# A change to a kernel

A Trainium2 kernel in raw Bass. Each change is traced through the code before it is run; then its result is given, and at the end why.

## The inputs

From the reference program:

~~~python
kernel_name = 'mk_decoder_postln_d2_seqx_r8_b80cb1'
~~~

The reference program's inputs, by name, type and shape:

~~~text
x: float32 [8, 128, 256]
ctx_2048: float32 [8, 128, 256]
L0_attn_qkv_w: float32 [768, 256]
L0_attn_qkv_b: float32 [768]
L0_attn_gate_w: float32 [256, 256]
L0_attn_gate_b: float32 [256]
L0_attn_proj_w: float32 [256, 256]
L0_attn_proj_b: float32 [256]
L0_attn_norm_w: float32 [256]
L0_xattn_ssm_kernel: float32 [16, 256]
L0_xattn_D: float32 [16]
L0_ffn_gate_weight: float32 [8, 256]
L0_ffn_gate_up_weights: float32 [8, 352, 256]
L0_ffn_down_weights: float32 [8, 256, 176]
L0_ffn_shared_gate_up: float32 [704, 256]
L0_ffn_shared_down: float32 [256, 352]
L1_attn_Wq: float32 [256, 2048]
L1_attn_bq: float32 [2048]
L1_attn_Wk: float32 [256, 128]
L1_attn_bk: float32 [128]
L1_attn_Wv: float32 [256, 128]
L1_attn_bv: float32 [128]
L1_attn_Wo: float32 [2048, 256]
L1_attn_bo: float32 [256]
L1_xattn_Wq: float32 [256, 256]
L1_xattn_Wk: float32 [256, 256]
L1_xattn_Wv: float32 [256, 256]
L1_ffn_Wr: float32 [256, 1]
L1_ffn_br: float32 [1]
L1_ffn_W1: float32 [256, 1024]
L1_ffn_b1: float32 [1024]
L1_ffn_W2: float32 [1024, 256]
L1_ffn_b2: float32 [256]
~~~

## The kernel

This version passes the check below. Parts that the changes do not touch are left out, as marked.

~~~python
from contextlib import ExitStack
import numpy as np
import concourse.bass as bass
from concourse import mybir
ALU = mybir.AluOpType
ACT = mybir.ActivationFunctionType
AX = mybir.AxisListType
F32 = mybir.dt.float32
BF16 = mybir.dt.bfloat16
U32 = mybir.dt.uint32
I32 = mybir.dt.int32
P = 128
B, T, C = 8, 128, 256
KC = C // P
PAIRS = B // 2
# ... lines 16 to 20 left out
H0, D0 = 16, 16
HS, DS = 16, 8
# ... lines 23 to 26 left out
H1, D1 = 16, 128
# ... lines 28 to 41 left out
def build(nc, a):
    ctx = ExitStack()
    with ctx:
# ... lines 45 to 50 left out
        PS = ctx.enter_context(nc.psum_tensor("PS", [P, 8, 512], F32))
        def bank(p, k):
            return PS[:, 4 * p + k, :]
        X = sb("X", [P, B, C])
        const = sb("const", [P, NCONST])
        ident_bf = sb("ident_bf", [P, P], BF16)
        causal_bf = sb("causal_bf", [P, P], BF16)
# ... lines 58 to 74 left out
        Y = big[:, :].rearrange("p (l b n) -> p l b n", l=2, b=B)
# ... lines 76 to 79 left out
        wq = late(KC * H1 * D1).rearrange("p (k n) -> p k n", k=KC)
        wkv = late(KC * 2 * D1).rearrange("p (k n) -> p k n", k=KC)
        wo = late(H1 * C).rearrange("p (k n) -> p k n", k=H1)
        bq = late(H1 * D1)
        bkv = late(2 * D1)
        bo = late(C)
# ... lines 86 to 93 left out
        Xc = sb("Xc", [P, 2, C])
        R = sb("R", [P, 2, C])
        XT = sb("XT", [P, 2, KC, P])
        WK = [sb(f"WK{i}", [P, 2, 2048]) for i in range(4)]
        xq = sb("xq", [P, 2, C], BF16)
        xqT = sb("xqT", [P, 2, KC, P], BF16)
# ... lines 100 to 104 left out
        mx = sb("mx", [P, 2, 16])
        nmx = sb("nmx", [P, 2, 16])
        rec = sb("rec", [P, 2, 64])
        msq = sb("msq", [P, 2, 64])
        rms = sb("rms", [P, 2, 64])
# ... lines 110 to 119 left out
        def cst(name, n=None):
            lo, hi = CONST_AT[name]
            return const[:, lo:hi if n is None else lo + n]
        ident = cst("ident")
# ... lines 124 to 129 left out
        x_in = [sem(f"x_in{p}") for p in range(2)]
        x_free = [sem(f"x_free{p}") for p in range(2)]
        stats = sem("stats")
        normed = sem("normed")
        ctx_in = [sem(f"ctx_in{p}") for p in range(2)]
# ... lines 135 to 141 stand in the diff
            "E": "xT xT_sb qkv sq pad qkT qkT_sb s exp oT oT_sb o",
            "F": "rest logit diag row rank keep ew esum w pick gath gath_sb up gelu down ol pickT pickT_sb back resid stats rstd out",
        }
# ... lines 145 to 150 stand in the diff
             "pick": w[:, 2048:3072].rearrange("p (b n) -> p b n", b=B),
             "pickT": w[:, 3072:4096].rearrange("p (b n) -> p b n", b=B)}
        w = WK[1][:, :, :].rearrange("p a b -> p (a b)")
        F["R"] = w[:, 0:2048].rearrange("p (b n) -> p b n", b=B)
        F["gath"] = w[:, 2048:2304].rearrange("p (k n) -> p k n", k=KC)
# ... lines 156 to 159 left out
        for i, n in enumerate(("logit", "max", "above", "tied", "rank", "keep", "e", "esum", "w", "ve", "rstd", "slot", "far")):
# ... lines 161 to 167 left out
        def head(j, c, before=0):
# ... lines 169 to 174 left out
        def qk_products(eng, p, half):
            qkv = WK[0][:, p, 0:3 * C].rearrange("p (n h d) -> p n h d", n=3, h=H0)
            hs = slice(half * H0 // 2, (half + 1) * H0 // 2)
# ... lines 178 to 180 left out
        def pv_products(eng, p, half):
            e = probs(p).rearrange("p (h g) -> p h g", h=H0)
            v = WK[0][:, p, 2 * C:3 * C].rearrange("p (g d) -> p d g", g=H0)
            hs = slice(half * H0 // 2, (half + 1) * H0 // 2)
            return eng.tensor_tensor(WK[1 + half][:, p, :].rearrange("p (h d g) -> p h d g", h=H0 // 2, d=D0),
                                     e[:, hs, :].unsqueeze(2).broadcast_to([P, H0 // 2, D0, H0]),
                                     v.unsqueeze(1).broadcast_to([P, H0 // 2, D0, H0]), ALU.mult)
        def probs(p):
            return WK[3][:, p, 0:H0 * H0]
        def PT3(p, i):
            return WK[2][:, p, i * 512:(i + 1) * 512]
# ... lines 192 to 200 left out
        def _(sp):
            sp.dma_start(const[:, :], a["const"]).then_inc(const_in, 16)
            sp.dma_start(ctxT, a["ctxT"]).then_inc(const_in, 16)
            sp.dma_start(d_skip[:, :], rows("d_skip", HS)).then_inc(const_in, 16)
            for dst, src in ((qkv_w, a["qkv_w"]), (proj_w, a["proj_w"]),
                             (qkv_b, rows("qkv_b", 3 * C)), (proj_b, rows("proj_b", C)),
                             (norm_w, rows("norm_w", C))):
                sp.dma_start(dst, src).then_inc(w0_in, 16)
            for p in range(2):
                sp.sem_inc(x_free[p], 1)
            for s in range(5):
                if s == 1:
                    for dst, src in ((router_w[:, :, :], a["router_w"]), (gu_w[:, :, :], a["gu_w"]), (w2, a["w2"])):
                        sp.dma_start(dst, src).then_inc(w2_in, 16)
                    sp.wait_ge(S["A_deq"], B)
# ... lines 216 to 222 stand in the diff
                    for dst, src in ((xwq, a["xwq"]), (xwkv, a["xwkv"])):
                        sp.dma_start(dst, src).then_inc(w4_in, 16)
                    for dst, src in ((wr, rows("wr", C)), (br, rows("br", 1)), (b1, a["b1"]),
                                     (w1, a["w1"]), (b2, rows("b2", C))):
                        sp.dma_start(dst, src).then_inc(w5_in, 16)
                with sp.Fori(PAIRS * s + 1, PAIRS * (s + 1) + 1) as n:
                    for p in range(2):
                        b = n * 2 + (p - 2 * PAIRS * s - 2)
                        if s:
                            sp.wait_ge(normed, n * 2 + (p - 2 * PAIRS * s - 2 + 1 + B * (s - 1) + 2))
# ... lines 233 to 235 left out
                        sp.wait_ge(x_free[p], n)
                        sp.dma_start(Xc[:, p, :], src).then_inc(x_in[p], 16)
                        if s == 0 and p == 1:
                            for c in range(HEADS_A_TURN):
                                h = n * HEADS_A_TURN + (c - HEADS_A_TURN)
                                sp.wait_ge(conv_mm, n * HEADS_A_TURN + (c + 1 - HEADS_A_TURN))
                                sp.dma_start(toep[:, c % 2, :], a["toep"][h, :, :]).then_inc(toep_in[c % 2], 16)
                        if s == 4:
                            sp.wait_ge(S["E_qkv"], n * 2 + (p - 2 * PAIRS * s - 2 + 1))
                            sp.dma_start(CT[:, p, :, :], a["ctxT"][:, b, :, :]).then_inc(ctx_in[p], 16)
            for b in range(B):
                sp.wait_ge(S["F_out"], b + 1)
                sp.dma_start(a["out"][b, :, :], X[:, b, :]).then_inc(S["F_rest"], 16)
            sp.wait_ge(S["F_rest"], 16 * B)
        @block.gpsimd
        def _(pool):
            pool.sem_inc(normed, 2)
            def norm_tail(j, p, s):
                pool.wait_ge(stats, nth(j, p, before=B * s))
                pool.tensor_tensor(ve[:, p, :], mv[:, p, 1:2], cst("ln_eps"), ALU.add)
                pool.drain()
                pool.tensor_tensor(rstd[:, p, :], ve[:, p, :], cst("minus_half", 1), ALU.pow)
                pool.drain()
                pool.tensor_scalar(R[:, p, :], R[:, p, :], mv[:, p, 0:1], rstd[:, p, :], ALU.subtract, ALU.mult)
                pool.drain()
                pool.tensor_copy(X[:, j * 2 + p, :], R[:, p, :]).then_inc(normed, 1)
# ... lines 262 to 267 left out
            with pool.Fori(0, PAIRS) as j:
# ... lines 269 to 273 left out
                for p in range(2):
                    pool.wait_ge(S["A_exp"], nth(j, p))
                    pv_products(pool, p, 1).then_inc(S["A_pv_hi"], 1)
                for p in range(2):
                    pool.wait_ge(S["A_ss"], nth(j, p))
                    pool.tensor_tensor(rms[:, p, 0:1], sm[:, p, 4:5], cst("minus_half", 1), ALU.pow).then_inc(S["A_rms"], 1)
                for p in range(2):
                    norm_tail(j, p, 0)
            with pool.Fori(0, PAIRS) as j:
                for p in range(2):
                    norm_tail(j, p, 1)
            with pool.Fori(0, PAIRS) as j:
                for p in range(2):
                    pool.wait_ge(S["C_dl"], nth(j, p))
# ... lines 288 to 314 stand in the diff
            pool.wait_ge(S["F_stats"], B)
            pool.tensor_scalar(F["ve"], F["mv"][:, :, 1], LN_EPS, None, ALU.add)
            pool.drain()
            pool.tensor_tensor(F["rstd"], F["ve"], cst("minus_half", B), ALU.pow).then_inc(S["F_rstd"], 1)
        @block.vector
        def _(dve):
            def ln_stats(j, p, s):
                dve.drain()
                dve.bn_stats(st[:, p, :], R[:, p, :])
                dve.drain()
                dve.bn_aggr(mv[:, p, :], st[:, p, :]).then_inc(stats, 1)
            def r_free(j, p, s):
                dve.wait_ge(normed, nth(j, p, before=B * s))
# ... lines 328 to 342 left out
            dve.tensor_copy(causal_bf[:, :], cst("causal")).then_inc(bf_made, 1)
            dve.wait_ge(w0_in, 80)
            dve.tensor_reduce(wsc[:, 0:1], qkv_w, AX.XY, ALU.add, apply_absolute_value=True)
            dve.tensor_reduce(wsc[:, 1:2], proj_w, AX.XY, ALU.add, apply_absolute_value=True).then_inc(w_abs, 1)
# ... lines 347 to 350 left out
            def conv_taps(j, cs):
                for c in cs:
                    dve.wait_ge(toep_in[c % 2], j * 32 + (16 * (c // 2) + 16))
                    dve.scalar_tensor_tensor(toep[:, c % 2, 0:P], ident, d_skip[:, bass.ds(j * HEADS_A_TURN + c, 1)],
                                             toep[:, c % 2, 0:P], ALU.mult, ALU.add).then_inc(conv_w, 1)
            with dve.Fori(0, PAIRS) as j:
                for p in range(2):
                    dve.wait_ge(x_in[p], j * 16 + 16)
                    quantise(j, p, Xc[:, p, :], 0, 2).then_inc(S["A_xq"], 1)
                for p in range(2):
# ... lines 361 to 363 left out
                    dve.scalar_tensor_tensor(WK[0][:, p, 2 * C:3 * C], bank(p, 2)[:, 0:C], sm[:, p, 1:2],
                                             qkv_b[:, 2 * C:3 * C], ALU.mult, ALU.add).then_inc(S["A_deq"], 1)
                conv_taps(j, (0, 1))
                dve.drain()
                for p in range(2):
# ... lines 369 to 371 left out
                    for half in range(2):
                        if half:
                            dve.wait_ge(S["A_qk_hi"], nth(j, p))
                        dve.tensor_reduce(e[:, half * 128:half * 128 + 128],
                                          WK[1 + half][:, p, :].rearrange("p (n d) -> p n d", d=D0), AX.X, ALU.add)
                    dve.drain()
                    dve.tensor_reduce(mx[:, p, :], e.rearrange("p (h g) -> p h g", h=H0), AX.X, ALU.max)
                    dve.drain()
                    dve.tensor_tensor(e.rearrange("p (h g) -> p h g", h=H0), e.rearrange("p (h g) -> p h g", h=H0),
                                      mx[:, p, :].unsqueeze(2).broadcast_to([P, H0, H0]), ALU.subtract)\
# ... lines 382 to 400 stand in the diff
                        .then_inc(S["A_ss"], 1)
                for p in range(2):
                    att = WK[3][:, p, 512:512 + C]
                    dve.wait_ge(S["A_rms"], nth(j, p))
                    dve.scalar_tensor_tensor(att, att, rms[:, p, 0:1], norm_w, ALU.mult, ALU.mult)
                    dve.drain()
                    quantise(j, p, att, 5, 3).then_inc(S["A_xq2"], 1)
                for p in range(2):
                    dve.wait_ge(S["A_y"], nth(j, p))
                    r_free(j, p, 0)
                    dve.scalar_tensor_tensor(R[:, p, :], bank(p, 2)[:, 0:C], sm[:, p, 6:7], proj_b, ALU.mult, ALU.add)
                    dve.drain()
                    dve.tensor_tensor(R[:, p, :], R[:, p, :], Xc[:, p, :], ALU.add).then_inc(x_free[p], 1)
                    ln_stats(j, p, 0)
            dve.wait_ge(conv_out, 2 + 2 * HS)
            with dve.Fori(0, PAIRS) as j:
# ... lines 417 to 429 stand in the diff
                    dve.tensor_tensor(R[:, p, :], bank(p, 1)[:, 0:C], Xc[:, p, :], ALU.add).then_inc(x_free[p], 1)
                    ln_stats(j, p, 1)
            NU = NE + 1
            with dve.Fori(0, PAIRS) as j:
                for p in range(2):
# ... lines 435 to 456 left out
                for p in range(2):
                    for e in range(NU):
                        dve.wait_ge(S["C_silu"], nth(j, p, NU, e + 1))
                        if e < NE:
                            i = dve.scalar_tensor_tensor(WK[1][:, p, e * FE:(e + 1) * FE], WK[0][:, p, e * FE:(e + 1) * FE],
                                                         cw[:, p, e:e + 1], bank(p, e % 4)[:, FE:2 * FE], ALU.mult, ALU.mult)
                        else:
                            i = dve.tensor_tensor(WK[1][:, p, NE * FE:NF], WK[0][:, p, NE * FE:NF],
                                                  bank(p, 1)[:, 0:FSH], ALU.mult)
                        i.then_inc(S["C_act"], 1)
                for p in range(2):
                    dve.wait_ge(S["C_y"], nth(j, p))
                    r_free(j, p, 2)
# ... lines 470 to 530 stand in the diff
                dve.tensor_scalar(y.bitcast(I32), t.bitcast(I32), -1.0, float(0x5F3759DF), ALU.mult, ALU.add)
                for _ in range(4):
                    dve.drain()
                    dve.scalar_tensor_tensor(t, y, -0.5, y, ALU.mult, ALU.mult)
                    dve.drain()
                    dve.tensor_tensor(t, t, x, ALU.mult)
                    dve.drain()
                    dve.scalar_tensor_tensor(y, t, 1.5, y, ALU.add, ALU.mult)
# ... lines 539 to 545 left out
            with dve.Fori(0, PAIRS) as j:
# ... lines 547 to 557 left out
                for p in range(2):
# ... lines 559 to 566 left out
                    dve.tensor_tensor(R[:, p, :], R[:, p, :], Xc[:, p, :], ALU.add).then_inc(x_free[p], 1)
# ... lines 568 to 581 left out
            for b in range(B):
                dve.tensor_scalar(F["tmp"][:, b, :], row[:, b, :], F["logit"][:, b:b + 1], 0.0, ALU.is_gt, ALU.add,
                                  accum_out=F["above"][:, b:b + 1])
# ... lines 585 to 602 left out
            dve.tensor_tensor(F["e"], F["e"], F["keep"], ALU.mult).then_inc(S["F_keep"], 1)
# ... lines 604 to 607 left out
            dve.tensor_scalar(F["R"], X[:, :, :], 2.0, None, ALU.mult)
# ... lines 609 to 612 left out
            dve.tensor_tensor(F["ol"], PS[:, 6, 0:C], b2, ALU.add).then_inc(S["F_ol"], 1)
            for b in range(B):
                dve.wait_ge(S["F_back"], b + 1)
                dve.scalar_tensor_tensor(F["R"][:, b, :], PS[:, b % 4, 0:C], F["w"][:, b:b + 1],
                                         F["R"][:, b, :], ALU.mult, ALU.add)
# ... lines 618 to 622 left out
            for b in range(B):
                dve.tensor_scalar(X[:, b, :], F["R"][:, b, :], F["mv"][:, b, 0:1], F["rstd"][:, b:b + 1],
                                  ALU.subtract, ALU.mult).then_inc(S["F_out"], 1)
        @block.scalar
        def _(act):
            def copy(dst, src):
                return act.activation(dst, src, ACT.Copy)
            act.sem_inc(conv_out, 2)
            def conv_copies(j, cs):
                for c in cs:
                    for l in range(2):
                        act.wait_ge(conv_half if l == 0 else conv_mm, head(j, c, before=2 * l))
# ... lines 635 to 639 left out
            with act.Fori(0, PAIRS) as j:
                for p in range(2):
                    act.wait_ge(S["A_xqT"], nth(j, p))
                    copy(xqT[:, p, :, :].rearrange("p k t -> p (k t)"), bank(p, 0)[:, 0:P].bitcast(BF16)).then_inc(S["A_xqT_sb"], 1)
                conv_copies(j, (0, 1))
                for p in range(2):
                    act.wait_ge(S["A_sub"], nth(j, p))
                    act.activation(probs(p), probs(p), ACT.Exp, scale=D0 ** -0.5).then_inc(S["A_exp"], 1)
                conv_copies(j, (2, 3))
                for p in range(2):
                    act.wait_ge(S["A_xq2T"], nth(j, p))
                    copy(xqT[:, p, :, :].rearrange("p k t -> p (k t)"), bank(p, 1)[:, 0:P].bitcast(BF16)).then_inc(S["A_xq2T_sb"], 1)
            def xt_copy(j, p, stage):
                act.wait_ge(S[f"{stage}_xT"], nth(j, p))
                copy(XT[:, p, :, :].rearrange("p k t -> p (k t)"), bank(p, 0)[:, 0:C]).then_inc(S[f"{stage}_xT_sb"], 1)
            NU = NE + 1
            with act.Fori(0, PAIRS) as j:
# ... lines 657 to 663 left out
                for p in range(2):
                    for i in range(4):
                        act.wait_ge(S["C_aT"], nth(j, p, 4, i + 1))
                        if i < 3:
                            last = copy(WK[2][:, p, i * 512:(i + 1) * 512], bank(p, i))
                        else:
# ... lines 670 to 701 stand in the diff
                    xt_copy(j, p, "E")
                for p in range(2):
                    act.wait_ge(S["E_qkv"], nth(j, p, before=2))
                    act.activation(WK[2][:, p, 0:512], bank(p, 1), ACT.Square, scale=D2 ** -0.5)
                    copy(VP(p)[:, :, 0:D2],
# ... lines 707 to 712 left out
                for p in range(2):
                    for n in range(8):
                        act.wait_ge(S["E_s"], nth(j, p, 8, n + 1))
                        act.activation(WK[1 + n // 4][:, p, (n % 4) * 512:(n % 4 + 1) * 512], bank(p, n % 4), ACT.Exp,
                                       scale=D2 ** -0.5).then_inc(S["E_exp"], 1)
                for p in range(2):
                    for i in range(2):
                        act.wait_ge(S["E_oT"], nth(j, p, 2, i + 1))
                        copy(OT(p)[:, i * 512:(i + 1) * 512], bank(p, i)).then_inc(S["E_oT_sb"], 1)
            act.wait_ge(S["F_rank"], 1)
            act.activation(F["e"], F["e"], ACT.Exp).then_inc(S["F_ew"], 1)
# ... lines 724 to 728 left out
            for f in range(NFF):
                act.wait_ge(S["F_up"], f + 1)
                act.activation(F["hid"][:, f, :], PS[:, f % 4, 0:P], ACT.Gelu,
                               bias=b1[:, f:f + 1]).then_inc(S["F_gelu"], 1)
        @block.tensor
        def _(pe):
            def turn_x(j, p, s, stage):
                pe.wait_ge(x_in[p], j * 16 + (s * 64 + 16))
                for k in range(KC):
                    last = pe.transpose(bank(p, 0)[:, k * P:(k + 1) * P], Xc[:, p, k * P:(k + 1) * P], ident)
                last.then_inc(S[f"{stage}_xT"], 1)
# ... lines 740 to 756 left out
            with pe.Fori(0, PAIRS) as j:
                for p in range(2):
                    pe.wait_ge(S["A_xq"], nth(j, p))
                    for k in range(KC):
                        last = pe.transpose(bank(p, 0)[:, 0:P].bitcast(BF16)[:, k * P:(k + 1) * P], xq[:, p, k * P:(k + 1) * P], ident_bf[:, :])
                    last.then_inc(S["A_xqT"], 1)
                for p in range(2):
                    pe.wait_ge(S["A_xqT_sb"], nth(j, p))
                    for n, (lo, hi) in enumerate(((0, 512), (512, 768))):
                        for k in range(KC):
                            last = pe.matmul(bank(p, 1 + n)[:, 0:hi - lo], xqT[:, p, k, :], qkv_sign[:, k, lo:hi],
                                             start=(k == 0), stop=(k == KC - 1))
# ... lines 769 to 774 stand in the diff
                    last.then_inc(S["A_xq2T"], 1)
                for p in range(2):
                    pe.wait_ge(S["A_xq2T_sb"], nth(j, p))
                    for k in range(KC):
                        last = pe.matmul(bank(p, 2)[:, 0:C], xqT[:, p, k, :], proj_sign[:, k, :], start=(k == 0), stop=(k == KC - 1))
                    last.then_inc(S["A_y"], 1)
            with pe.Fori(0, PAIRS) as j:
# ... lines 782 to 790 stand in the diff
            with pe.Fori(0, PAIRS) as j:
                for p in range(2):
                    turn_x(j, p, 2, "C")
                for p in range(2):
                    pe.wait_ge(S["C_xT_sb"], nth(j, p))
                    for k in range(KC):
                        last = pe.matmul(bank(p, 1)[:, 0:NE], XT[:, p, k, :], router_w[:, k, :], start=(k == 0), stop=(k == KC - 1))
# ... lines 798 to 814 left out
                for p in range(2):
                    pe.wait_ge(S["C_act"], nth(j, p, NU, NU))
                    for i in range(4):
                        for f in range(4 * i, min(4 * i + 4, NFT)):
                            w = min(P, NF - f * P)
                            last = pe.transpose(bank(p, i)[0:w, (f % 4) * P:(f % 4 + 1) * P], WK[1][:, p, f * P:f * P + w], ident)
                        last.then_inc(S["C_aT"], 1)
                for p in range(2):
                    pe.wait_ge(S["C_aT_sb"], nth(j, p))
                    for f in range(NFT):
                        w = min(P, NF - f * P)
                        last = pe.matmul(bank(p, 0)[:, 0:C], WK[2][0:w, p, f * P:(f + 1) * P], down_w[0:w, f, :],
# ... lines 827 to 886 stand in the diff
                    turn_x(j, p, 4, "E")
                for p in range(2):
                    pe.wait_ge(ctx_in[p], j * 16 + 16)
                    for k in range(KC):
                        pe.matmul(bank(p, 1)[:, C:2 * C], CT[:, p, k, :], xwkv[:, k, 0:C], start=(k == 0), stop=(k == KC - 1))
# ... lines 892 to 976 left out
    put("cos", np.tile(np.cos(ang), (1, 2)))
# ... lines 978 to 1013 left out
        "wq": tiles(g["L1_attn_Wq"][:, qcols]), "bq": g["L1_attn_bq"][qcols],
        "wkv": tiles(np.concatenate([g["L1_attn_Wk"][:, halves], g["L1_attn_Wv"]], axis=1)),
        "bkv": np.concatenate([g["L1_attn_bk"][halves], g["L1_attn_bv"]]),
        "wo": tiles(g["L1_attn_Wo"]), "bo": g["L1_attn_bo"],
# ... lines 1018 to 1030 left out
~~~

## The check

Each version is built for the chip and then run in the instruction-level simulator with its race detector on. The run must end, and the outputs must be finite and agree with the reference within bounds. A version can fail by a data race, a semaphore race, a deadlock, NaN or inf, wrong values, a read of memory that it has not written, or a refusal by the build. The simulator fills memory that was never written with NaN and refuses most reads of bytes that still belong to an earlier tile. The race detector takes semaphore waits and drains, with what follows from them, as order. Queue order serves between TensorE's matmuls and transposes, except in the row-tile case below; on another engine it does not order a compute instruction's write after an earlier compute instruction's read, whatever the distance. It also counts as data races, when nothing orders them, two engines on one PSUM bank and 32-partition quadrant, reads included; two matmuls from different row tiles of one tiling mode into one bank and quadrant; and two Pool instructions in which different Q7 cores both read or both write the same 16 partitions, the cores being counted from each operand's start partition. A wait on an engine's compute instruction covers its earlier compute instructions. Most reads of SBUF or PSUM bytes last written under another tensor's name are refused, padding included.

## Change 1, to the kernel above

~~~diff
--- before.py
+++ after.py
@@ -135,7 +135,7 @@
         toep_in = [sem(f"toep_in{p}") for p in range(2)]
         conv_w, conv_kv, conv_half, conv_mm, conv_out = (sem(n) for n in ("conv_w", "conv_kv", "conv_half", "conv_mm", "conv_out"))
         names = {
-            "A": "xq xqT xqT_sb qkv deq qk_hi sub exp pv_hi ss rms xq2 xq2T xq2T_sb y",
+            "A": "xq xqT xqT_sb qkv deq qk_hi sub exp pv_lo pv_hi att ss rms xq2 xq2T xq2T_sb y",
             "B": "xT g o",
             "C": "xT xT_sb lg dl ex cw gu silu act aT aT_sb y",
             "D": "xT xT_sb kv kvb q qb rot half qkT qkT_sb s max exp rsum pn pT pT_sa pT_sv o o_sa o_sv y",
@@ -145,6 +145,13 @@
         S = {f"{stage}_{n}": sem(f"{stage}_{n}") for stage, text in names.items() for n in text.split()}
         def nth(j, p, per=1, k=1, before=0):
             return j * (2 * per) + (p * per + k + before)
+        def staggered(eng, turn):
+            turn((0, 0), None)
+            turn((0, 1), (0, 0))
+            with eng.Fori(1, PAIRS) as j:
+                turn((j, 0), (j - 1, 1))
+                turn((j, 1), (j, 0))
+            turn(None, (PAIRS - 1, 1))
         w = WK[0][:, :, :].rearrange("p a b -> p (a b)")
         F = {"diag": w[:, 0:1024].rearrange("p (b n) -> p b n", b=B),
              "tmp": w[:, 1024:2048].rearrange("p (b n) -> p b n", b=B),
@@ -216,7 +223,7 @@
                     sp.wait_ge(conv_kv, HS)
                     sp.dma_start(down_w, a["down_w"]).then_inc(w2_in, 16)
                 if s == 2:
-                    sp.wait_ge(S["B_g"], B)
+                    sp.wait_ge(S["B_g"], 2 * B)
                     for dst, src in ((wq, a["wq"]), (wkv, a["wkv"]), (wo, a["wo"]), (bq, rows("bq", H1 * D1)),
                                      (bkv, rows("bkv", 2 * D1)), (bo, rows("bo", C))):
                         sp.dma_start(dst, src).then_inc(w3_in, 16)
@@ -288,27 +295,32 @@
                     pool.tensor_tensor(ex[:, p, :], cst("euler"), dl[:, p, :], ALU.pow).then_inc(S["C_ex"], 1)
                 for p in range(2):
                     norm_tail(j, p, 2)
-            with pool.Fori(0, PAIRS) as j:
-                for p in range(2):
-                    q = WK[0][:, p, :].rearrange("p (h t d) -> p h t d", h=H1, t=2)
-                    o = WK[1][:, p, :].rearrange("p (h t d) -> p h t d", h=H1, t=2)
-                    sin = cst("sin").rearrange("p (t d) -> p t d", t=2)
-                    for i in range(4):
-                        pool.wait_ge(S["D_qb"], nth(j, p, 4, i + 1))
-                        hs = slice(4 * i, 4 * i + 4)
-                        for t in range(2):
-                            last = pool.tensor_tensor(o[:, hs, t, :], q[:, hs, 1 - t, :],
-                                                      sin[:, t:t + 1, :].broadcast_to([P, 4, D1 // 2]), ALU.mult)
-                        last.then_inc(S["D_half"], 1)
-                for p in range(2):
-                    e = WK[1][:, p, :].rearrange("p (h k) -> p h k", h=H1)
-                    for i in range(4):
-                        hs = slice(4 * i, 4 * i + 4)
-                        pool.wait_ge(S["D_rsum"], nth(j, p, 4, i + 1))
-                        pool.tensor_tensor(e[:, hs, :], e[:, hs, :], rec[:, p, hs].unsqueeze(2).broadcast_to([P, 4, T]), ALU.mult)\
-                            .then_inc(S["D_pn"], 1)
-                for p in range(2):
-                    norm_tail(j, p, 3)
+            def rotate_half(j, p):
+                q = WK[0][:, p, :].rearrange("p (h t d) -> p h t d", h=H1, t=2)
+                o = WK[1][:, p, :].rearrange("p (h t d) -> p h t d", h=H1, t=2)
+                sin = cst("sin").rearrange("p (t d) -> p t d", t=2)
+                for i in range(4):
+                    pool.wait_ge(S["D_qb"], nth(j, p, 4, i + 1))
+                    hs = slice(4 * i, 4 * i + 4)
+                    for t in range(2):
+                        last = pool.tensor_tensor(o[:, hs, t, :], q[:, hs, 1 - t, :],
+                                                  sin[:, t:t + 1, :].broadcast_to([P, 4, D1 // 2]), ALU.mult)
+                    last.then_inc(S["D_half"], 1)
+            def divide(j, p):
+                e = WK[1][:, p, :].rearrange("p (h k) -> p h k", h=H1)
+                for i in range(4):
+                    hs = slice(4 * i, 4 * i + 4)
+                    pool.wait_ge(S["D_rsum"], nth(j, p, 4, i + 1))
+                    pool.tensor_tensor(e[:, hs, :], e[:, hs, :], rec[:, p, hs].unsqueeze(2).broadcast_to([P, 4, T]), ALU.mult)\
+                        .then_inc(S["D_pn"], 1)
+            def turn(new, old):
+                if old:
+                    divide(*old)
+                if new:
+                    rotate_half(*new)
+                if old:
+                    norm_tail(*old, 3)
+            staggered(pool, turn)
             with pool.Fori(0, PAIRS) as j:
                 for p in range(2):
                     norm_tail(j, p, 4)
@@ -382,19 +394,17 @@
                         .then_inc(S["A_sub"], 1)
                 conv_taps(j, (2, 3))
                 for p in range(2):
+                    dve.wait_ge(S["A_exp"], nth(j, p))
+                    pv_products(dve, p, 0).then_inc(S["A_pv_lo"], 1)
+                    dve.tensor_reduce(nmx[:, p, :], probs(p).rearrange("p (h g) -> p h g", h=H0), AX.X, ALU.add)
+                    dve.drain()
+                    dve.reciprocal(rec[:, p, 0:H0], nmx[:, p, :])
+                    dve.drain()
+                for p in range(2):
                     att = WK[3][:, p, 512:512 + C]
-                    dve.wait_ge(S["A_exp"], nth(j, p))
-                    dve.tensor_reduce(nmx[:, p, :], probs(p).rearrange("p (h g) -> p h g", h=H0), AX.X, ALU.add)
-                    pv_products(dve, p, 0)
-                    dve.drain()
-                    dve.reciprocal(rec[:, p, 0:H0], nmx[:, p, :])
-                    for half in range(2):
-                        if half:
-                            dve.wait_ge(S["A_pv_hi"], nth(j, p))
-                        dve.tensor_reduce(att[:, half * 128:half * 128 + 128],
-                                          WK[1 + half][:, p, :].rearrange("p (n g) -> p n g", g=H0), AX.X, ALU.add)
-                    dve.drain()
-                    dve.tensor_tensor(att.rearrange("p (h d) -> p h d", d=D0), att.rearrange("p (h d) -> p h d", d=D0),
+                    dve.wait_ge(S["A_att"], nth(j, p))
+                    dve.tensor_tensor(att.rearrange("p (h d) -> p h d", d=D0),
+                                      bank(p, 1)[:, 0:C].rearrange("p (h d) -> p h d", d=D0),
                                       rec[:, p, 0:H0].unsqueeze(2).broadcast_to([P, H0, D0]), ALU.mult)
                     dve.drain()
                     dve.tensor_tensor_reduce(XN_q[:, p, :], att, att, 1.0 / C, RMS_EPS, ALU.mult, ALU.add, sm[:, p, 4:5])\
@@ -417,13 +427,11 @@
                 for p in range(2):
                     dve.wait_ge(S["B_xT"], nth(j, p))
                     for l in range(2):
-                        dve.tensor_tensor(WK[0][:, p, l * 1024:(l + 1) * 1024].rearrange("p (n j) -> p n j", j=DS),
-                                          Y[:, l, j * 2 + p, :].rearrange("p (n j) -> p n j", j=DS),
-                                          bank(p, 0)[:, l * P:(l + 1) * P].unsqueeze(2).broadcast_to([P, P, DS]), ALU.mult)
-                    dve.drain()
-                    dve.tensor_reduce(WK[1][:, p, 0:2 * P].rearrange("p (n j) -> p n j", j=DS),
-                                      WK[0][:, p, :].rearrange("p (n i j) -> p n j i", i=DS, j=DS),
-                                      AX.X, ALU.add).then_inc(S["B_g"], 1)
+                        dve.tensor_tensor(WK[0][:, p, l * 1024:(l + 1) * 1024].rearrange("p (i h j) -> p h i j", i=DS, j=DS),
+                                          Y[:, l, j * 2 + p, :].rearrange("p (h i j) -> p h i j", i=DS, j=DS),
+                                          bank(p, 0)[:, l * P:(l + 1) * P].rearrange("p (h i) -> p h i", i=DS)
+                                          .unsqueeze(3).broadcast_to([P, HS, DS, DS]), ALU.mult)\
+                            .then_inc(S["B_g"], 1)
                 for p in range(2):
                     dve.wait_ge(S["B_o"], nth(j, p))
                     r_free(j, p, 1)
@@ -470,61 +478,72 @@
                     dve.tensor_tensor(R[:, p, :], bank(p, 0)[:, 0:C], Xc[:, p, :], ALU.add).then_inc(x_free[p], 1)
                     ln_stats(j, p, 2)
             dve.wait_ge(w3_in, 96)
-            with dve.Fori(0, PAIRS) as j:
-                for p in range(2):
-                    q = WK[0][:, p, :]
-                    k = WK[3][:, p, 0:2 * D1]
-                    kt = WK[3][:, p, 2 * D1:3 * D1]
-                    sin = cst("sin")
-                    cos = cst("cos")
-                    dve.wait_ge(S["D_kv"], nth(j, p))
-                    dve.tensor_tensor(k, bank(p, 0)[:, 0:2 * D1], bkv, ALU.add).then_inc(S["D_kvb"], 1)
-                    dve.drain()
-                    for t in range(2):
-                        dve.tensor_tensor(kt[:, t * 64:t * 64 + 64], k[:, 64 - t * 64:128 - t * 64], sin[:, t * 64:t * 64 + 64], ALU.mult)
-                    dve.drain()
-                    dve.tensor_tensor(k[:, 0:D1], k[:, 0:D1], cos, ALU.mult)
-                    dve.drain()
-                    dve.tensor_tensor(k[:, 0:D1], k[:, 0:D1], kt, ALU.add)
-                    for i in range(4):
-                        dve.wait_ge(S["D_q"], nth(j, p, 4, i + 1))
-                        dve.tensor_tensor(q[:, i * 512:(i + 1) * 512], bank(p, (i + 1) % 4), bq[:, i * 512:(i + 1) * 512],
-                                          ALU.add).then_inc(S["D_qb"], 1)
-                for p in range(2):
-                    for i in range(4):
-                        q = WK[0][:, p, i * 512:(i + 1) * 512]
-                        dve.wait_ge(S["D_half"], nth(j, p, 4, i + 1))
-                        dve.tensor_tensor(q.rearrange("p (h d) -> p h d", d=D1), q.rearrange("p (h d) -> p h d", d=D1),
-                                          cst("cos").unsqueeze(1).broadcast_to([P, 4, D1]), ALU.mult)
-                        dve.drain()
-                        dve.tensor_tensor(q, q, WK[1][:, p, i * 512:(i + 1) * 512], ALU.add).then_inc(S["D_rot"], 1)
-                for p in range(2):
-                    for i in range(4):
-                        hs = slice(4 * i, 4 * i + 4)
-                        dve.wait_ge(S["D_s"], nth(j, p, 4, i + 1))
-                        dve.tensor_reduce(mx[:, p, hs], bank(p, (i + 1) % 4).rearrange("p (g t) -> p g t", g=4), AX.X, ALU.max)
-                        dve.drain()
-                        dve.tensor_scalar(nmx[:, p, hs], mx[:, p, hs], -(D1 ** -0.5), None, ALU.mult).then_inc(S["D_max"], 1)
-                for p in range(2):
-                    for i in range(4):
-                        hs = slice(4 * i, 4 * i + 4)
-                        dve.wait_ge(S["D_exp"], nth(j, p, 4, i + 1))
-                        dve.reciprocal(rec[:, p, hs], msq[:, p, hs]).then_inc(S["D_rsum"], 1)
-                for p in range(2):
-                    for i in range(2, 4):
-                        dve.wait_ge(S["D_pT"], nth(j, p, 4, i + 1))
-                        dve.tensor_copy(PT3(p, i), bank(p, (i + 1) % 4)).then_inc(S["D_pT_sv"], 1)
-                for p in range(2):
-                    for i in range(2, 4):
-                        dve.wait_ge(S["D_o"], nth(j, p, 4, i + 1))
-                        dve.tensor_copy(WK[0][:, p, i * 512:(i + 1) * 512], bank(p, (i + 1) % 4)).then_inc(S["D_o_sv"], 1)
-                for p in range(2):
-                    r_free(j, p, 3)
-                    dve.tensor_tensor(R[:, p, :], Xc[:, p, :], bo, ALU.add)
-                    dve.drain()
-                    dve.wait_ge(S["D_y"], nth(j, p))
-                    dve.tensor_tensor(R[:, p, :], bank(p, 1)[:, 0:C], R[:, p, :], ALU.add).then_inc(x_free[p], 1)
-                    ln_stats(j, p, 3)
+            def bias(j, p):
+                q = WK[0][:, p, :]
+                k = WK[3][:, p, 0:2 * D1]
+                kt = WK[3][:, p, 2 * D1:3 * D1]
+                sin = cst("sin")
+                dve.wait_ge(S["D_kv"], nth(j, p))
+                dve.tensor_tensor(k, bank(p, 0)[:, 0:2 * D1], bkv, ALU.add).then_inc(S["D_kvb"], 1)
+                dve.drain()
+                for t in range(2):
+                    dve.tensor_tensor(kt[:, t * 64:t * 64 + 64], k[:, 64 - t * 64:128 - t * 64], sin[:, t * 64:t * 64 + 64], ALU.mult)
+                dve.drain()
+                dve.tensor_tensor(k[:, 0:D1], k[:, 0:D1], cst("cos"), ALU.mult)
+                dve.drain()
+                dve.tensor_tensor(k[:, 0:D1], k[:, 0:D1], kt, ALU.add)
+                r_free(j, p, 3)
+                dve.tensor_tensor(R[:, p, :], Xc[:, p, :], bo, ALU.add).then_inc(x_free[p], 1)
+                for i in range(4):
+                    dve.wait_ge(S["D_q"], nth(j, p, 4, i + 1))
+                    dve.tensor_tensor(q[:, i * 512:(i + 1) * 512], bank(p, (i + 1) % 4), bq[:, i * 512:(i + 1) * 512],
+                                      ALU.add).then_inc(S["D_qb"], 1)
+            def rotate(j, p):
+                for i in range(4):
+                    q = WK[0][:, p, i * 512:(i + 1) * 512]
+                    dve.wait_ge(S["D_half"], nth(j, p, 4, i + 1))
+                    dve.tensor_tensor(q.rearrange("p (h d) -> p h d", d=D1), q.rearrange("p (h d) -> p h d", d=D1),
+                                      cst("cos").unsqueeze(1).broadcast_to([P, 4, D1]), ALU.mult)
+                    dve.drain()
+                    dve.tensor_tensor(q, q, WK[1][:, p, i * 512:(i + 1) * 512], ALU.add).then_inc(S["D_rot"], 1)
+            def row_max(j, p):
+                for i in range(4):
+                    hs = slice(4 * i, 4 * i + 4)
+                    dve.wait_ge(S["D_s"], nth(j, p, 4, i + 1))
+                    dve.tensor_reduce(mx[:, p, hs], bank(p, (i + 1) % 4).rearrange("p (g t) -> p g t", g=4), AX.X, ALU.max)
+                    dve.drain()
+                    dve.tensor_scalar(nmx[:, p, hs], mx[:, p, hs], -(D1 ** -0.5), None, ALU.mult).then_inc(S["D_max"], 1)
+            def one_over_sum(j, p):
+                for i in range(4):
+                    hs = slice(4 * i, 4 * i + 4)
+                    dve.wait_ge(S["D_exp"], nth(j, p, 4, i + 1))
+                    dve.reciprocal(rec[:, p, hs], msq[:, p, hs]).then_inc(S["D_rsum"], 1)
+            def copy_pT(j, p):
+                for i in range(2, 4):
+                    dve.wait_ge(S["D_pT"], nth(j, p, 4, i + 1))
+                    dve.tensor_copy(PT3(p, i), bank(p, (i + 1) % 4)).then_inc(S["D_pT_sv"], 1)
+            def copy_o(j, p):
+                for i in range(2, 4):
+                    dve.wait_ge(S["D_o"], nth(j, p, 4, i + 1))
+                    dve.tensor_copy(WK[0][:, p, i * 512:(i + 1) * 512], bank(p, (i + 1) % 4)).then_inc(S["D_o_sv"], 1)
+            def residual(j, p):
+                dve.wait_ge(S["D_y"], nth(j, p))
+                dve.tensor_tensor(R[:, p, :], bank(p, 1)[:, 0:C], R[:, p, :], ALU.add)
+                ln_stats(j, p, 3)
+            def turn(new, old):
+                if old:
+                    row_max(*old)
+                    one_over_sum(*old)
+                if new:
+                    bias(*new)
+                if old:
+                    copy_pT(*old)
+                    copy_o(*old)
+                if new:
+                    rotate(*new)
+                if old:
+                    residual(*old)
+            staggered(dve, turn)
             def inv_sqrt(x, y, t):
                 dve.tensor_scalar(t.bitcast(I32), x.bitcast(I32), 1, None, ALU.logical_shift_right)
                 dve.drain()
@@ -670,32 +689,40 @@
                             copy(WK[2][:, p, 1536:1664], bank(p, 3)[:, 0:P])
                             last = copy(WK[2][0:NF - 13 * P, p, 1664:1792], bank(p, 3)[0:NF - 13 * P, P:2 * P])
                     last.then_inc(S["C_aT_sb"], 1)
-            with act.Fori(0, PAIRS) as j:
-                for p in range(2):
-                    xt_copy(j, p, "D")
-                for p in range(2):
-                    act.wait_ge(S["D_qkT"], nth(j, p, 5, 1))
-                    copy(WK[3][:, p, 512:512 + P], bank(p, 0)[:, 0:P]).then_inc(S["D_qkT_sb"], 1)
-                    for i in range(4):
-                        act.wait_ge(S["D_qkT"], nth(j, p, 5, i + 2))
-                        copy(WK[2][:, p, i * 512:(i + 1) * 512], bank(p, (i + 1) % 4)).then_inc(S["D_qkT_sb"], 1)
-                for p in range(2):
-                    for i in range(4):
-                        act.wait_ge(S["D_max"], nth(j, p, 4, i + 1))
-                        for n in range(4):
-                            h = 4 * i + n
-                            last = act.activation(WK[1][:, p, h * T:(h + 1) * T], bank(p, (i + 1) % 4)[:, n * T:(n + 1) * T],
-                                                  ACT.Exp, bias=nmx[:, p, h:h + 1], scale=D1 ** -0.5,
-                                                  accum_out=msq[:, p, h:h + 1])
-                        last.then_inc(S["D_exp"], 1)
-                for p in range(2):
-                    for i in range(2):
-                        act.wait_ge(S["D_pT"], nth(j, p, 4, i + 1))
-                        copy(PT3(p, i), bank(p, i + 1)).then_inc(S["D_pT_sa"], 1)
-                for p in range(2):
-                    for i in range(2):
-                        act.wait_ge(S["D_o"], nth(j, p, 4, i + 1))
-                        copy(WK[0][:, p, i * 512:(i + 1) * 512], bank(p, i + 1)).then_inc(S["D_o_sa"], 1)
+            def copy_qkT(j, p):
+                act.wait_ge(S["D_qkT"], nth(j, p, 5, 1))
+                copy(WK[3][:, p, 512:512 + P], bank(p, 0)[:, 0:P]).then_inc(S["D_qkT_sb"], 1)
+                for i in range(4):
+                    act.wait_ge(S["D_qkT"], nth(j, p, 5, i + 2))
+                    copy(WK[2][:, p, i * 512:(i + 1) * 512], bank(p, (i + 1) % 4)).then_inc(S["D_qkT_sb"], 1)
+            def exponentials(j, p):
+                for i in range(4):
+                    act.wait_ge(S["D_max"], nth(j, p, 4, i + 1))
+                    for n in range(4):
+                        h = 4 * i + n
+                        last = act.activation(WK[1][:, p, h * T:(h + 1) * T], bank(p, (i + 1) % 4)[:, n * T:(n + 1) * T],
+                                              ACT.Exp, bias=nmx[:, p, h:h + 1], scale=D1 ** -0.5,
+                                              accum_out=msq[:, p, h:h + 1])
+                    last.then_inc(S["D_exp"], 1)
+            def copy_pT(j, p):
+                for i in range(2):
+                    act.wait_ge(S["D_pT"], nth(j, p, 4, i + 1))
+                    copy(PT3(p, i), bank(p, i + 1)).then_inc(S["D_pT_sa"], 1)
+            def copy_o(j, p):
+                for i in range(2):
+                    act.wait_ge(S["D_o"], nth(j, p, 4, i + 1))
+                    copy(WK[0][:, p, i * 512:(i + 1) * 512], bank(p, i + 1)).then_inc(S["D_o_sa"], 1)
+            def turn(new, old):
+                if old:
+                    exponentials(*old)
+                if new:
+                    xt_copy(*new, "D")
+                if old:
+                    copy_pT(*old)
+                    copy_o(*old)
+                if new:
+                    copy_qkT(*new)
+            staggered(act, turn)
             act.wait_ge(pads_clear, 1)
             with act.Fori(0, PAIRS) as j:
                 for p in range(2):
@@ -769,6 +796,14 @@
                     last.then_inc(S["A_qkv"], 1)
                 conv_heads(j, range(HEADS_A_TURN))
                 for p in range(2):
+                    for half, made in enumerate((S["A_pv_lo"], S["A_pv_hi"])):
+                        pe.wait_ge(made, nth(j, p))
+                        for g in range(H0):
+                            last = pe.matmul(bank(p, 1)[:, half * P:(half + 1) * P], ident,
+                                             WK[1 + half][:, p, :].rearrange("p (n g) -> p g n", g=H0)[:, g, :],
+                                             start=(g == 0), stop=(g == H0 - 1))
+                    last.then_inc(S["A_att"], 1)
+                for p in range(2):
                     pe.wait_ge(S["A_xq2"], nth(j, p))
                     for k in range(KC):
                         last = pe.transpose(bank(p, 1)[:, 0:P].bitcast(BF16)[:, k * P:(k + 1) * P], xq[:, p, k * P:(k + 1) * P], ident_bf[:, :])
@@ -782,9 +817,12 @@
                 for p in range(2):
                     turn_x(j, p, 1, "B")
                 for p in range(2):
-                    pe.wait_ge(S["B_g"], nth(j, p))
                     for l in range(2):
-                        last = pe.transpose(bank(p, 1)[:, l * P:(l + 1) * P], WK[1][:, p, l * P:(l + 1) * P], ident)
+                        pe.wait_ge(S["B_g"], nth(j, p, 2, l + 1))
+                        for i in range(DS):
+                            c = l * 1024 + i * P
+                            last = pe.matmul(bank(p, 1)[:, l * P:(l + 1) * P], WK[0][:, p, c:c + P], ident,
+                                             start=(i == 0), stop=(i == DS - 1))
                     last.then_inc(S["B_o"], 1)
             NU = NE + 1
             pe.wait_ge(w2_in, 64)
@@ -827,60 +865,74 @@
                                          start=(f == 0), stop=(f == NFT - 1))
                     last.then_inc(S["C_y"], 1)
             pe.wait_ge(w3_in, 96)
-            with pe.Fori(0, PAIRS) as j:
-                for p in range(2):
-                    turn_x(j, p, 3, "D")
-                for p in range(2):
-                    pe.wait_ge(S["D_xT_sb"], nth(j, p))
+            def keys_values(j, p):
+                pe.wait_ge(S["D_xT_sb"], nth(j, p))
+                for k in range(KC):
+                    last = pe.matmul(bank(p, 0)[:, 0:2 * D1], XT[:, p, k, :], wkv[:, k, :], start=(k == 0), stop=(k == KC - 1))
+                last.then_inc(S["D_kv"], 1)
+            def queries(j, p):
+                pe.wait_ge(stats, nth(j - 1, p, before=3 * B))
+                for i in range(4):
+                    if i == 3:
+                        pe.wait_ge(S["D_kvb"], nth(j, p))
                     for k in range(KC):
-                        last = pe.matmul(bank(p, 0)[:, 0:2 * D1], XT[:, p, k, :], wkv[:, k, :], start=(k == 0), stop=(k == KC - 1))
-                    last.then_inc(S["D_kv"], 1)
-                    for i in range(4):
-                        if i == 3:
-                            pe.wait_ge(S["D_kvb"], nth(j, p))
-                        for k in range(KC):
-                            last = pe.matmul(bank(p, (i + 1) % 4), XT[:, p, k, :], wq[:, k, i * 512:(i + 1) * 512],
-                                             start=(k == 0), stop=(k == KC - 1))
-                        last.then_inc(S["D_q"], 1)
-                for p in range(2):
-                    pe.wait_ge(S["D_qb"], nth(j, p, 4, 1))
-                    pe.transpose(bank(p, 0)[:, 0:P], WK[3][:, p, 0:D1], ident).then_inc(S["D_qkT"], 1)
-                    for i in range(4):
-                        pe.wait_ge(S["D_rot"], nth(j, p, 4, i + 1))
-                        if i == 3:
-                            pe.wait_ge(S["D_qkT_sb"], nth(j, p, 5, 1))
-                        for n in range(4):
-                            c = (4 * i + n) * D1
-                            last = pe.transpose(bank(p, (i + 1) % 4)[:, n * T:(n + 1) * T], WK[0][:, p, c:c + D1], ident)
-                        last.then_inc(S["D_qkT"], 1)
-                for p in range(2):
-                    for i in range(4):
-                        b = (i + 1) % 4
-                        pe.wait_ge(S["D_qkT_sb"], nth(j, p, 5, i + 2))
-                        pe.matmul(bank(p, b), ident_bf[:, :], causal_bf[:, :].unsqueeze(1).broadcast_to([P, 4, P]), start=True, stop=True)
-                        for n in range(4):
-                            c = (4 * i + n) * T
-                            last = pe.matmul(bank(p, b)[:, n * T:(n + 1) * T], WK[2][:, p, c:c + T], WK[3][:, p, 512:512 + P],
-                                             start=False, stop=True, skip_group_check=True)
-                        last.then_inc(S["D_s"], 1)
-                for p in range(2):
-                    for i in range(4):
-                        pe.wait_ge(S["D_pn"], nth(j, p, 4, i + 1))
-                        for n in range(4):
-                            c = (4 * i + n) * T
-                            last = pe.transpose(bank(p, (i + 1) % 4)[:, n * T:(n + 1) * T], WK[1][:, p, c:c + T], ident)
-                        last.then_inc(S["D_pT"], 1)
-                for p in range(2):
-                    for i in range(4):
-                        pe.wait_ge(S["D_pT_sa" if i < 2 else "D_pT_sv"], nth(j, p, 2, i % 2 + 1))
-                        pe.matmul(bank(p, (i + 1) % 4), WK[3][:, p, D1:2 * D1], PT3(p, i), start=True, stop=True).then_inc(S["D_o"], 1)
-                for p in range(2):
-                    for i in range(4):
-                        pe.wait_ge(S["D_o_sa" if i < 2 else "D_o_sv"], nth(j, p, 2, i % 2 + 1))
-                        for h in range(4 * i, 4 * i + 4):
-                            last = pe.matmul(bank(p, 1)[:, 0:C], WK[0][:, p, h * T:(h + 1) * T], wo[:, h, :],
-                                             start=(h == 0), stop=(h == H1 - 1))
-                    last.then_inc(S["D_y"], 1)
+                        last = pe.matmul(bank(p, (i + 1) % 4), XT[:, p, k, :], wq[:, k, i * 512:(i + 1) * 512],
+                                         start=(k == 0), stop=(k == KC - 1))
+                    last.then_inc(S["D_q"], 1)
+            def transpose_qk(j, p):
+                pe.wait_ge(S["D_qb"], nth(j, p, 4, 4))
+                pe.transpose(bank(p, 0)[:, 0:P], WK[3][:, p, 0:D1], ident).then_inc(S["D_qkT"], 1)
+                for i in range(4):
+                    pe.wait_ge(S["D_rot"], nth(j, p, 4, i + 1))
+                    if i == 3:
+                        pe.wait_ge(S["D_qkT_sb"], nth(j, p, 5, 1))
+                    for n in range(4):
+                        c = (4 * i + n) * D1
+                        last = pe.transpose(bank(p, (i + 1) % 4)[:, n * T:(n + 1) * T], WK[0][:, p, c:c + D1], ident)
+                    last.then_inc(S["D_qkT"], 1)
+            def scores(j, p):
+                for i in range(4):
+                    b = (i + 1) % 4
+                    pe.wait_ge(S["D_qkT_sb"], nth(j, p, 5, i + 2))
+                    pe.matmul(bank(p, b), ident_bf[:, :], causal_bf[:, :].unsqueeze(1).broadcast_to([P, 4, P]), start=True, stop=True)
+                    for n in range(4):
+                        c = (4 * i + n) * T
+                        last = pe.matmul(bank(p, b)[:, n * T:(n + 1) * T], WK[2][:, p, c:c + T], WK[3][:, p, 512:512 + P],
+                                         start=False, stop=True, skip_group_check=True)
+                    last.then_inc(S["D_s"], 1)
+            def transpose_p(j, p):
+                for i in range(4):
+                    pe.wait_ge(S["D_pn"], nth(j, p, 4, i + 1))
+                    for n in range(4):
+                        c = (4 * i + n) * T
+                        last = pe.transpose(bank(p, (i + 1) % 4)[:, n * T:(n + 1) * T], WK[1][:, p, c:c + T], ident)
+                    last.then_inc(S["D_pT"], 1)
+            def heads_out(j, p):
+                for i in range(4):
+                    pe.wait_ge(S["D_pT_sa" if i < 2 else "D_pT_sv"], nth(j, p, 2, i % 2 + 1))
+                    pe.matmul(bank(p, (i + 1) % 4), WK[3][:, p, D1:2 * D1], PT3(p, i), start=True, stop=True).then_inc(S["D_o"], 1)
+            def project(j, p):
+                for i in range(4):
+                    pe.wait_ge(S["D_o_sa" if i < 2 else "D_o_sv"], nth(j, p, 2, i % 2 + 1))
+                    for h in range(4 * i, 4 * i + 4):
+                        last = pe.matmul(bank(p, 1)[:, 0:C], WK[0][:, p, h * T:(h + 1) * T], wo[:, h, :],
+                                         start=(h == 0), stop=(h == H1 - 1))
+                last.then_inc(S["D_y"], 1)
+            def turn(new, old):
+                if old:
+                    scores(*old)
+                if new:
+                    turn_x(*new, 3, "D")
+                    keys_values(*new)
+                    queries(*new)
+                if old:
+                    transpose_p(*old)
+                    heads_out(*old)
+                if new:
+                    transpose_qk(*new)
+                if old:
+                    project(*old)
+            staggered(pe, turn)
             pe.wait_ge(w4_in, 32)
             with pe.Fori(0, PAIRS) as j:
                 for p in range(2):
~~~

### Trace

1. The hunks, in order.
- Names: `pv_lo` and `att` are added to stage A.
- `staggered` is added: turns (item m new, item m-1 old) for 8 items, with the loop over `j` from 1.
- SP: the `B_g` wait goes from `B` to `2 * B`.
- Pool stage D is cut into `rotate_half`, `divide` and `norm_tail` and staggered.
- DVE stage A: the two attention reduces go; `att` is read from `bank(p, 1)`.
- DVE stage B: products are stored (i h j) in WK[0]; the reduce is gone and there are two `B_g` increments per item.
- DVE stage D is staggered; `x_free` moves into `bias`.
- ACT stage D is staggered.
- PE stage A: identity matmuls sum WK[1] and WK[2] into `bank(p, 1)`.
- PE stage B: 8 matmuls per l against `ident`.
- PE stage D is staggered, with a `stats` wait in `queries` and `D_qb` at 4.

2. Stage A arithmetic. Each half of the products is 2048 values as (n g), n = 128, g = 16. The view `"p (n g) -> p g n"` at g has 128 columns at step 16. `ident` as the stationary operand gives ident.T @ chunk, so 16 matmuls add over g. Half 0 goes to columns 0:128, half 1 to 128:256 of one bank. Does the second `start` damage the first group? It clears the bank's bits, not its data, as the Trainium skill's PSUM page has it. Half 0 is complete by then and nothing more is added to it, so it stands.

3. Stage A bank and buffers. `bank(p, 1)` held q and k; some of its dequantising lines are left out, but `A_deq` and later DVE work precede `A_pv_lo`. `xq2T` writes the bank after `A_xq2`, which follows the DVE read of the sums. The removed DVE wait on `A_pv_hi` also protected `probs` and v from the next trip while Pool read them. PE now waits for `pv_hi`, raises `A_att`, and DVE waits on that before its next trip, so the order survives. The same wait lets DVE rewrite WK[1]; Pool rewrites WK[2] only after the next `A_deq`.

4. Stage A on DVE. `pv_products(dve, p, 0)` overwrites WK[1], last read by the q·k reduce; drains lie between. `nmx`, drain, `reciprocal`, drain, then `rec` is read: ordered. The `att` multiply has one PSUM input and one SBUF input, which VectorE may take. Could waiting for `A_att` close a cycle? PE does `conv_heads` first, needing DVE taps (2,3), which come before the products, and ACT copies that do not need `att`. No printed line closes a cycle.

5. Stage B. Before: g[h, j] = sum over i of Y[h, i, j] x[h, i]. Now WK[0] at l*1024 + i*128 holds the 128 values (h j) for one i. `matmul(..., WK[0] chunk, ident)` gives chunk.T, and 8 of them sum over i: the same transposed result. Counts: item 0 waits for 1, 2; item 1 for 3, 4; item 7 for 15, 16. SP's 16 is every product, hence the last read of Y. WK[0] is rewritten only after DVE's `B_o` wait, and `bank(p, 1)` after its DVE read through `x_free` and `x_in`.

6. Stage D, deadlock. In turn m, PE runs scores(m-1), keys and queries(m), transpose_p and heads_out(m-1), transpose_qk(m), project(m-1). DVE runs max and reciprocal(m-1), bias(m), copies(m-1), rotate(m), residual(m-1). ACT runs exp(m-1), xT(m), copies(m-1), qkT(m). Pool runs divide(m-1), half(m), tail(m-1).
The chain goes forward. First turn: only the new half; last turn: only the old half. Both agree on all four engines.

7. Stage D counts. `queries` waits for `stats` >= 2(j-1)+p+1+24. For items 0 and 1 that is 23 and 24, already made by stages A to C. For item 2 it is 25, the residual of item 0; for item 7 it is 30, item 5. This protects y in `bank(p, 1)` in place of the moved `x_free`. The `r_free` wait in `bias(m)` is 2j+p+1+24; with Pool's initial 2, that means tails to item m-2 of the stage. Tail m-2 was in the previous turn, so R[p] is free and no cycle arises.

8. Moved `x_free`. Does SP overwrite Xc too early? `D_kv` follows the PE transposes of Xc, and the increment sits on DVE's last read. R lives from `bias` to `residual`, with drains in `rotate` or the next `row_max` between them.

9. Stage D buffers of one p.
- WK[0]: q, then o after `D_o` (PE waited on `D_rot`), then the next q after `D_q`, which follows project.
- WK[1]: rotated half, exp after `D_max`, divided p, next half after a `D_qb` that follows transpose_p.
- WK[2]: qT, pT after `D_pT`, next qT after `D_qkT`.
- WK[3]: v is rewritten only after a later `D_kv`.
- Bank 0: kT waits for `D_qb` 4, so the biased query read of bank 0 is over. Its i == 3 write waits for `D_qkT_sb`.
- Scores wait per bank for ACT's copies; transpose_p waits through `D_pn`, `D_rsum` and `D_exp`.

10. Handing over to stage E. Stage E writes `bank(p, 1)[:, C:2 * C]` after `ctx_in[p]`. Formerly `x_free` sat on the read of y. For p = 0, residual(6) precedes DVE's row_max(7), which PE needs: ordered. For p = 1, item 7's `x_free` now comes before residual(7), and neither `x_in` nor `normed` for items 0 and 1 covers it. Does PE's write race with the read? `act.wait_ge(pads_clear, 1)` precedes ACT's first stage-E xT copy, and PE needs that copy for its products of item 0. Who raises `pads_clear` is left out, as is the rest of that PE loop. If DVE raises it after stage D, the read is ordered; the printed lines do not settle this.

11. Step 10 again: Pool has no line between its stage D and its `norm_tail(j, p, 4)` loop, and a clear of working buffers in use during stage D cannot come before it. DVE has left-out lines just before its stage-E loop. That fits an increment after residual(7), so the printed text proves no race, though this place is the least certain.

12. Weighing: sums, counts, turns and buffers of stages A, B and D close on printed waits. The riskiest access in the changed code is the new queries over y in `bank(p, 1)`, closed by `pe.wait_ge(stats, nth(j - 1, p, before=3 * B))`. What remains is the bank race at the entry to stage E, possible only if `pads_clear` does not follow DVE's last residual. The forecast is a pass.

Verdict before the run: it passes the check (chance of passing: 73 in 100).

### Result

The version passed the check.

## Why change 1 passed

A near version failed with a data race:

~~~text
PsumBankConflict: PSUM bank conflict (core 0): DVE READ(PS) and the earlier PE WRITE(PS) both use PSUM bank 0, partitions 0-31, and nothing orders them: the earlier instruction is PE instruction #958 and engine DVE is only synchronized with PE instructions through #957.
Prior Instruction I-2765 :  PE Matmult wait:S[D_qb]>=1 out=[dt.float32@PS_set:[[4096, 128], [1, 128]]] in=[dt.float32@const_set:[[1041, 128], [1, 128]], dt.float32@WK3_set:[[4096, 128], [1, 128]]] start_tensor_calc=True stop_tensor_calc=True is_transpose=True tile_size=(128, 128) tile_position=(0, 0)  update:S[D_qkT]++1
[cut]
~~~

From that version to this one:

~~~diff
--- before.py
+++ after.py
@@ -881,5 +881,5 @@
                     last.then_inc(S["D_q"], 1)
             def transpose_qk(j, p):
-                pe.wait_ge(S["D_qb"], nth(j, p, 4, 1))
+                pe.wait_ge(S["D_qb"], nth(j, p, 4, 4))
                 pe.transpose(bank(p, 0)[:, 0:P], WK[3][:, p, 0:D1], ident).then_inc(S["D_qkT"], 1)
                 for i in range(4):
~~~

The place most easily broken is `bank(p, 0)`, which serves several uses in one turn, among them keys and values, the fourth query block (`(i + 1) % 4` is 0 at i = 3), then the transposed key from `transpose_qk`. DVE's fourth bias add reads it and raises `D_qb` to 4 for item 0. PE now waits `nth(j, p, 4, 4)`, which is 4 there, so that read is over before the transpose writes.

The near version kept `nth(j, p, 4, 1)`. Its message prints that transpose with `wait:S[D_qb]>=1`, writing 128 columns of PSUM bank 0 from `WK3` and `const`. DVE was synchronized only through PE #957, and the transpose is #958. The DVE read is likely the i = 3 add; the message does not print it.

The same wait of 1 stood in the kernel before the change, with other protection. For p = 0, PE first passed p = 1's `D_kvb` wait, which DVE raises after all four adds of p = 0. For p = 1, PE first passed p = 0's `D_rot` waits, which follow both items' adds. Taking one item per turn removes both.

The rule is the check's: two engines on one PSUM bank and quadrant, reads included, need an order. The Trainium skill's PSUM page calls such an overlap a hardware error.

The trace in hindsight. The forecast was right. Step 9 decided it: "kT waits for `D_qb` 4, so the biased query read of bank 0 is over." That is exactly the line the near version lacked. Step 12 named another access, the queries over y, as riskiest; its `stats` wait recounts correctly (23, 24, 25 and 30 for items 0, 1, 2 and 7).



Step 10 rested on left-out lines about `pads_clear`, and step 11 guessed where it is raised. The pass shows that the detector found no race at the entry to stage E; which line orders residual(7) there stays unprinted. Step 3 also leaned on left-out q·k and dequantising lines.

To carry over. When a loop over two items is recut into one item per turn, recheck each wait on the first of several increments: the other item's waits may have been what ordered the later reads of a reused PSUM bank.
